# A change to a kernel

A Trainium2 kernel in raw Bass. Each change is traced through the code before it is run; then its result is given, and at the end why.

## The inputs

The reference program's inputs, by name, type and shape:

~~~text
L0_attn_x: float32 [1, 4096, 256]
L0_attn_W_in: float32 [4384, 256]
L0_attn_b_in: float32 [4384]
L0_attn_conv_w: float32 [2304, 4]
L0_attn_dt_bias: float32 [32]
L0_attn_A_log: float32 [32]
L0_attn_D: float32 [32]
L0_attn_norm_w: float32 [2048]
L0_attn_W_out: float32 [256, 2048]
L0_attn_b_out: float32 [256]
L0_ffn_w_gate: float32 [16, 256]
L0_ffn_w1_e: float32 [16, 128, 256]
L0_ffn_w3_e: float32 [16, 128, 256]
L0_ffn_w2_e: float32 [16, 256, 128]
L0_ffn_w1_s: float32 [256, 256]
L0_ffn_w3_s: float32 [256, 256]
L0_ffn_w2_s: float32 [256, 256]
L1_attn_Wq: float32 [256, 256]
L1_attn_gq: float32 [256]
L1_attn_bq: float32 [256]
L1_attn_Wk: float32 [256, 256]
L1_attn_gk: float32 [256]
L1_attn_bk: float32 [256]
L1_attn_Wv: float32 [256, 256]
L1_attn_gv: float32 [256]
L1_attn_bv: float32 [256]
L1_attn_Wp: float32 [256, 256]
L1_attn_bp: float32 [256]
L1_ffn_Wg: float32 [8, 256]
L1_ffn_W1: float32 [8, 512, 256]
L1_ffn_W2: float32 [8, 512, 256]
L1_ffn_W3: float32 [8, 256, 512]
~~~

## The kernel

This version passes the check below. Parts that the changes do not touch are left out, as marked.

~~~python
import numpy as np
import concourse.bass as bass
from concourse import mybir
from contextlib import ExitStack
F32 = mybir.dt.float32
I32 = mybir.dt.int32
ALU = mybir.AluOpType
ACT = mybir.ActivationFunctionType
AX = mybir.AxisListType
ds = bass.ds
P = 128
S, D = 4096, 256
T = S // P
KD = D // P
# ... lines 15 to 18 left out
H, HP, N = 32, 64, 128
INTER = H * HP
CH = INTER // P
CC = CH + 2
TAPS = 4
TB = 2
BLK = TB * P
NB = S // BLK
NQ = 4
HQ = H // NQ
CQ = CH // NQ
GW = HQ * HP
STEPS = TB * NQ
# ... lines 32 to 34 left out
SSD_EPS = 1e-5
E0, K0, F0, GR0, TG0 = 16, 4, 128, 4, 2
E1, K1, F1 = 8, 2, 512
# ... lines 38 to 45 stand in the diff
HD = 16
BN_EPS = 1e-5
V_TH, SHARP = 1.0, 4.0
# ... lines 49 to 62 left out
def reached(eng, sem, step, ring=0, per=1):
# ... lines 64 to 66 left out
def landed(eng, sems, step, ring=0):
# ... lines 68 to 72 left out
        self.eng, self.sem, self.count = eng, sem, 0
# ... lines 74 to 81 left out
def tokens(dram, t, n=1):
# ... lines 83 to 104 left out
def constants(nc, top, sem):
    sb = lambda n, s, d=F32: top.enter_context(nc.sbuf_tensor(n, s, d))
# ... lines 107 to 109 left out
        "before": sb("before", [P, P]),
        "ones": sb("ones", [P, P]),
    }
    zeroed, built = sem("const_zeroed"), sem("const_built")
    with nc.Block() as block:
        @block.gpsimd
        def _(pool):
# ... lines 117 to 119 left out
            nc.gpsimd.memset(k["ones"][:], 1.0).then_inc(zeroed, 1)
            pool.wait_ge(zeroed, 4)
            for name, op, fill in (("ident", ALU.not_equal, 1.0), ("upto", ALU.is_ge, 0.0),
                                   ("before", ALU.is_gt, 0.0)):
                nc.gpsimd.affine_select(out=k[name][:], in_=k[name][:], compare_op=op, fill=fill, base=0,
                                        pattern=[[1, P]], channel_multiplier=-1).then_inc(built, 1)
            pool.wait_ge(built, 3)
    return k
def norm_phase(nc, sem, tag, k, xs, x_dram, xnT, rows, w_small, small, ns, loads, stats=None, blank=None):
    ctx = ExitStack()
    sb = lambda n, s, d=F32: ctx.enter_context(nc.sbuf_tensor(tag + n, s, d))
    ps = lambda n: ctx.enter_context(nc.psum_tensor(tag + n, [P, GT], F32))
    with ctx:
# ... lines 133 to 144 left out
        with nc.Block() as block:
            @block.sync
            def _(sp):
# ... lines 148 to 152 left out
                def step(s):
                    g = s.back(1)
                    if g.inside(NG):
                        reached(sp, s_xn, g)
                        sp.dma_start(tokens(rows, g.n * BIG, BIG), xn[:, g.slot(4)]).then_inc(s_row[g.slot(4)], 16)
# ... lines 158 to 218 left out
            def _(pe):
                def step(s):
# ... lines 221 to 237 left out
                    if q.inside(NG):
                        reached(pe, s_qc, q, 1)
                        reached(pe, s_pc, q)
                        for u in range(BIG):
                            ins = nc.tensor.transpose(q_ps[:, u * P:(u + 1) * P],
# ... lines 243 to 249 stand in the diff
    with ctx:
        sc, masked, sel, wgt, rank, pos, tmp = (sb(n, [P, T, e_n]) for n in (
            "sc", "masked", "sel", "wgt", "rank", "pos", "rtmp"))
        cmp = sb("cmp", [P, T, e_n, e_n])
        gs, grank, pair, gcmp = (sb(n, [P, T, GR0]) for n in ("gs", "grank", "pair", "gsel")) if groups else (None,) * 4
# ... lines 255 to 260 stand in the diff
        posf = sb("posf", [P, T, k_n])
        gates = sb("gates", [P, T, k_n])
        tokid, rowid = sb("tokid", [P, T], I32), sb("rowid", [P, T, k_n], I32)
        ji, jf = sb("ji", [1, nt], I32), sb("jf", [1, nt])
        ecmp = sb("ecmp", [1, nt, e_n])
        ef = sb("ef", [1, nt])
        if table is not None:
            padid, fill = sb("padid", [P, nt], I32), sb("fill", [P, nt, PAY], I32)
# ... lines 269 to 272 left out
        s_iota, s_pad, s_zero, s_zeroed = (sem(tag + n) for n in ("iotas", "pads", "filled", "table_filled"))
        W = T * e_n
        with nc.Block() as block:
            @block.scalar
            def _(act):
                if groups:
                    nc.scalar.activation(sc[:], small[:, :, 0:e_n], ACT.Sigmoid).then_inc(s_sc, 1)
                else:
                    nc.scalar.activation(sc[:], small[:, :, 0:e_n], ACT.Copy).then_inc(s_sc, 1)
# ... lines 282 to 286 left out
            def _(pe):
                pe.wait_ge(s_sel, 1)
                nc.tensor.matmul(within[:, 0:W], k["before"][:], sel[:].rearrange("p t e -> p (t e)"),
                                 start=True, stop=True)
                nc.tensor.matmul(totals[:, 0:W], k["ones"][:], sel[:].rearrange("p t e -> p (t e)"),
                                 start=True, stop=True).then_inc(s_pre, 1)
                if extra:
                    extra["tensor"](pe)
            @block.gpsimd
            def _(pool):
                for buf in (gpc, cmp) if groups else (cmp,):
# ... lines 298 to 304 stand in the diff
                    pool.wait_ge(s_pad, 2)
                    nc.gpsimd.tensor_copy(fill[:, :, 2], padid[:]).then_inc(s_zero, 1)
                if extra:
                    extra["gpsimd"](pool)
            @block.sync
            def _(sp):
                if table is not None:
                    sp.wait_ge(s_zero, 1)
                    sp.dma_start(table.rearrange("(p a) b -> p a b", p=P), fill[:]).then_inc(s_zeroed, 16)
# ... lines 314 to 319 stand in the diff
                v = nc.vector
                def ranks(dst, src, n, buf):
                    for e in range(n):
                        one = src[:, :, e:e + 1]
                        if e + 1 < n:
                            ins = v.tensor_tensor(buf[:, :, e + 1:, e], one.to_broadcast([P, T, n - 1 - e]), src[:, :, e + 1:], ALU.is_ge)
                        if e:
                            ins = v.tensor_tensor(buf[:, :, :e, e], one.to_broadcast([P, T, e]), src[:, :, :e], ALU.is_gt)
# ... lines 328 to 373 left out
                link(v.tensor_tensor_scan(endt[:], k["ones"][:, 0:e_n], ntf[:], 0.0, ALU.mult, ALU.add))
                link(v.tensor_tensor(base[:], endt[:], ntf[:], ALU.subtract))
                link(v.tensor_tensor(pos[:], incl[:], tot, ALU.subtract))
                link(v.tensor_tensor(pos[:], pos[:], within[:, 0:W].rearrange("p (t e) -> p t e", e=e_n), ALU.add))
                link(v.scalar_tensor_tensor(pos[:], middle(base[:], T), float(P), pos[:], ALU.mult, ALU.add))
                for q in range(k_n):
# ... lines 380 to 383 left out
                link(v.tensor_copy(posi[:], posf[:]))
                dve.wait_ge(s_iota, 3)
                if table is not None:
# ... lines 387 to 393 stand in the diff
                link(v.tensor_scalar(etab[:], ef[:], float(e_n - 1), None, ALU.min))
                if extra:
                    extra["vector"](dve)
def scatter_slots(pool, posi, pay, table, tiles, k_n, s_scat):
    for t in tiles:
        for q in range(k_n):
            pool.indirect_dma_start(table, bass.IndirectOffsetOnAxis(posi[:, t, q:q + 1], 0),
                                    pay[:, t, q, :], None).then_inc(s_scat, 16)
def decay_work(nc, ctx, sem, k, small, bias_dt, a_log, dt, tabs, acum_dram, eacum_dram, w_out, norm_col, s_weights, big):
    sb = lambda n, s, d=F32: ctx.enter_context(nc.sbuf_tensor(n, s, d))
# ... lines 404 to 416 left out
    half = lambda ap, n: ap[:, n * T // 2:(n + 1) * T // 2, :]
    def gpsimd(pool):
        v = nc.gpsimd
        link = Chain(pool, s_ch)
# ... lines 421 to 432 left out
        link = Chain(dve, s_rec)
# ... lines 434 to 448 left out
        link = Chain(dve, s_ch2)
# ... lines 450 to 457 left out
    def scalar(act):
# ... lines 459 to 471 left out
        nc.scalar.activation(tabs[:, :, 1:3, :].rearrange("p t a h -> p t (a h)"),
                             tabs[:, :, 1:3, :].rearrange("p t a h -> p t (a h)"), ACT.Exp).then_inc(s_exp, 1)
# ... lines 474 to 478 left out
            ins = nc.tensor.matmul(tot_ps[n][:], k["ones"][:], flat[:, n * cols:(n + 1) * cols], start=True, stop=True)
# ... lines 480 to 485 left out
    def sync(sp):
# ... lines 487 to 489 left out
        for b in range(1, VB):
            sp.dma_start(acum_dram.rearrange("t q b h l -> (t q) b h l")[:, b, :, 0:b * VW],
                         far[:, :, 0:b * VW].to_broadcast([P, HQ, b * VW])).then_inc(s_st, 16)
# ... lines 493 to 503 left out
class Events:
    def __init__(self, sem, per, base=0):
        self.sem, self.per, self.base = sem, per, base
    def wait(self, eng, i, n):
        value = i * self.per + n + self.base
        if value > 0:
            eng.wait_ge(self.sem, value)
DEPTH = 2
def slots(body):
    for n in range(NB * NQ + DEPTH):
        def at(lag):
            i, q = divmod(n - lag, NQ)
# ... lines 516 to 522 stand in the diff
    PW = BLK + OLD
    with ctx:
        cv = sb("cv", [P, 6, BLK])
        hT = sb("hT", [P, CC, BLK])
        cT = sb("cT", [P, BLK])
        gT = sb("gT", [P, 2 * CQ, BLK])
# ... lines 529 to 534 left out
        er = sb("er", [P, TB, HQ, P])
        y1 = sb("y1", [P, GW])
        hdd = sb("hdd", [P, 2, GW])
# ... lines 538 to 543 stand in the diff
        xrow = sb("xrow", [P, TB, K0, RW])
        bank = lambda n: ctx.enter_context(nc.psum_tensor("m_" + n, [P, GT], F32))
        hp, gp, up, tr, out_ps = [bank("hp0"), bank("hp1")], bank("gp"), bank("up"), bank("tr"), bank("out")
        yt = [bank("yt0"), bank("yt1")]
        ev = lambda name, per, base=0: Events(sem("m_" + name), per, base)
        conv_of = lambda c: c + 2 if c < CH else c - CH
        chunk_of = lambda n: n - 2 if n >= 2 else CH + n
        hproj, heva, tapped = ev("h_projected", CC), ev("h_kept", CC), ev("tapped", CC * OLD)
        silued = ev("silued", CC // 2)
        gproj, gkept = ev("g_projected", CH), ev("g_kept", CH)
        turned, turn_kept = ev("turned", CC), ev("turn_kept", CC)
        ta_done, tb_done, c_copied = ev("sums_copied", 1), ev("decays_copied", 1), ev("c_copied", 1)
        exped, mixed, scaled = ev("exped", STEPS), ev("mixed", STEPS), ev("c_scaled", STEPS)
        off, upd, diag = ev("off_done", STEPS), ev("update_done", STEPS), ev("diag_done", STEPS)
        y3d, gated = ev("y3_done", STEPS), ev("gated", STEPS)
# ... lines 559 to 565 stand in the diff
        s_scat = [sem.lasting(f"m_scattered{n}") for n in range(TB)]
        s_row = [sem(f"m_token_rows{n}") for n in range(TB)]
        s_bias, s_init, s_dve = (sem("m_" + n) for n in ("tap_bias", "init", "bias_chain"))
        rows_e = eacum_dram.rearrange("t h l -> t (h l)")
        def fresh(q):
            first = [0, 1] if q == 0 else []
            own = [conv_of(q * CQ + c) for c in range(CQ)]
            soon = first + own[:2]
            return soon + [None] * (4 - len(soon)), own[2:]
        with nc.Block() as block:
            @block.sync
            def _(sp):
                def token_rows(i, t):
                    if i:
                        sp.wait_ge(s_scat[t], i * (K0 * 16))
                    row = tokens(rows, i * TB + t)
                    sp.dma_start(xrow[:, t, :, 0:D], row.to_broadcast([P, K0, D])).then_inc(s_row[t], 16)
                    sp.dma_start(xrow[:, t, :, D:RW].bitcast(I32), pay[:, i * TB + t]).then_inc(s_row[t], 16)
                def body(w, u, v):
# ... lines 585 to 593 left out
                    for t in range(TB):
# ... lines 595 to 597 left out
                        sp.dma_start(ar[:, s % 4].rearrange("p h l -> p (h l)"),
                                     src.unsqueeze(1).to_broadcast([VB, VW, HQ * P])).then_inc(s_ar[s % 4], 16)
# ... lines 600 to 605 left out
                sp.sem_inc(s_mo, 16)
                slots(body)
                sp.wait_ge(s_mo, NB * 16 + 16)
# ... lines 609 to 615 stand in the diff
                    s = q * TB + t
                    pool.wait_ge(s_er[t], (i * NQ + q) * 16 + 16)
                    c_copied.wait(pool, i, 1)
                    g.tensor_tensor(er[:, t], er[:, t], middle(cT[:, t * P:(t + 1) * P], HQ), ALU.mult).then_inc(scaled.sem, 1)
                def weigh(i, q, t):
                    s = q * TB + t
                    turn_kept.wait(pool, i, 2 + (q + 1) * CQ)
# ... lines 623 to 633 left out
                def add_squares(i, q, t):
                    s = q * TB + t
                    if q == 0:
                        return
# ... lines 638 to 643 stand in the diff
                        for n in range(q * TB, q * TB + TB):
                            t, r = divmod(n, K0)
                            if r == 0:
                                pool.wait_ge(s_row[t], i * 32 + 32)
                            pool.indirect_dma_start(by_slot, bass.IndirectOffsetOnAxis(posi[:, i * TB + t, r:r + 1], 0),
                                                    xrow[:, t, r, :], None).then_inc(s_scat[t], 16)
                    if u:
# ... lines 651 to 654 left out
                        weigh(i, q, 1)
                        age(i, q, 0)
# ... lines 657 to 665 stand in the diff
            @block.scalar
            def _(act):
                a = nc.scalar.activation
                act.wait_ge(s_bias, 1)
                def first_tap(i, n):
# ... lines 671 to 673 left out
                    a(cv[:, n % 6, :], hp[n % 2][:, OLD:PW], ACT.Identity, bias=bsum[:, c:c + 1],
                      scale=conv[:, c, OLD:TAPS]).then_inc(heva.sem, 1)
                def silu(i, q, pair):
                    n = pair * 2
                    tapped.wait(act, i, (n + 2) * OLD)
                    if pair:
                        y3d.wait(act, i, (q + 1) * TB - STEPS)
                    else:
                        turned.wait(act, i, 2 - CC)
                        c_copied.wait(act, i, 0)
                    a(hT[:, n:n + 2, :], cv[:, n % 6:n % 6 + 2, :], ACT.Silu).then_inc(silued.sem, 1)
                def gate(i, q, c):
                    gproj.wait(act, i, q * CQ + c + 1)
                    outd.wait(act, i, (q - 1) * TB)
                    squared.wait(act, i, (q - 1) * TB)
                    cc = q * CQ + c
                    a(gT[:, q % 2 * CQ + c, :], gp[:, 0:BLK], ACT.Silu, bias=bias[:, cc:cc + 1]).then_inc(gkept.sem, 1)
                def square(i, q, t):
                    s = q * TB + t
                    gated.wait(act, i, s + 1)
                    src = gT[:, q % 2 * CQ:(q % 2 + 1) * CQ, t * P:(t + 1) * P]
                    if q:
# ... lines 696 to 702 stand in the diff
                    act.wait_ge(s_ar[s % 4], (i * 2 + s // 4) * 16 + 16)
                    ta_done.wait(act, i, 1)
                    for h in range(HQ):
                        row = ar[:, s % 4, h, :]
                        ins = a(row, row, ACT.Exp, bias=ta[:, t, q * HQ + h:q * HQ + h + 1])
                    ins.then_inc(exped.sem, 1)
                def body(w, u, v):
# ... lines 710 to 714 left out
                    for c in range(CQ):
# ... lines 716 to 721 left out
                        if c == 1 and v:
                            square(*v, 1)
# ... lines 724 to 727 left out
                    if v and v[1] == NQ - 1:
                        i = v[0]
                        outd.wait(act, i, STEPS)
                        act.wait_ge(s_mo, i * 16 + 16)
# ... lines 732 to 741 stand in the diff
                v_ = nc.vector
                link = Chain(dve, s_dve)
                b, w_ = bias[:, CH:CH + CC], lambda j: conv[:, :, j]
# ... lines 745 to 766 left out
                def mix(i, q, t):
                    s = q * TB + t
                    exped.wait(dve, i, s + 1)
                    turn_kept.wait(dve, i, 1)
                    v_.scalar_tensor_tensor(ar[:, s % 4], ar[:, s % 4], 3.0e38, middle(gm[:, t, :], HQ),
                                            ALU.min, ALU.mult).then_inc(mixed.sem, 1)
                def keep(i, q, c):
# ... lines 774 to 777 left out
                    v_.tensor_tensor(hdt[:, q % 2, :, c * P:(c + 1) * P].rearrange("p t (h d) -> p t h d", d=HP),
                                     tr[:, 0:BLK].rearrange("p (t h d) -> p t h d", t=TB, d=HP),
                                     dt[:, ds(i * TB, TB), 2 * cc:2 * cc + 2].unsqueeze(3)
                                     .to_broadcast([P, TB, 2, HP]), ALU.mult).then_inc(turn_kept.sem, 1)
# ... lines 782 to 787 left out
                def finish(i, q, t):
# ... lines 789 to 797 left out
                    gkept.wait(dve, i, (q + 1) * CQ)
                    gg = gT[:, q % 2 * CQ:(q % 2 + 1) * CQ, t * P:(t + 1) * P]
                    v_.tensor_tensor(gg, gg, y1[:].rearrange("p (c l) -> p c l", l=P), ALU.mult).then_inc(gated.sem, 1)
                def body(w, u, v):
                    soon, late = fresh(w[1]) if w else ([None] * 4, [])
                    if w and w[1] == 0:
                        exped.wait(dve, w[0], 0)
                        v_.tensor_copy(ta[:], tabs[:, ds(w[0] * TB, TB), 0, :]).then_inc(ta_done.sem, 1)
                    if u and u[1] == 0:
# ... lines 807 to 812 left out
                        v_.tensor_copy(tb[:], tabs[:, ds(i * TB, TB), 1:3, :]).then_inc(tb_done.sem, 1)
                        src = tr[:, 0:BLK].rearrange("p (t c) -> p t c", t=TB)
                        turned.wait(dve, i, 1)
                        v_.tensor_tensor(gm[:], src, middle(k["upto"][:], TB), ALU.mult).then_inc(turn_kept.sem, 1)
                        turned.wait(dve, i, 2)
                        upd.wait(dve, i, 0)
                        v_.tensor_copy(btok[:], src).then_inc(turn_kept.sem, 1)
# ... lines 820 to 840 left out
            def _(pe):
                mm = nc.tensor.matmul
# ... lines 843 to 856 left out
                def turn(i, n):
                    turn_kept.wait(pe, i, n)
                    silued.wait(pe, i, n // 2 + 1 if n >= 2 else 1)
                    for t in range(TB):
                        rows = slice(t * P, (t + 1) * P)
# ... lines 862 to 866 left out
                def from_state(i, q, t):
# ... lines 868 to 871 left out
                    for h in range(HQ):
                        hc, c = (q * HQ + h) * HP, h // 2
                        half = slice(h % 2 * HP, (h % 2 + 1) * HP)
# ... lines 875 to 877 left out
                def update(i, q, t):
# ... lines 879 to 881 left out
                    mm(up[:], btok[:, t, :], hdd[:, s % 2], start=True, stop=True).then_inc(upd.sem, 1)
                def inside(i, q, t):
                    s = q * TB + t
                    mixed.wait(pe, i, s + 1)
                    for h in range(HQ):
                        c = h // 2
                        half = slice(h % 2 * HP, (h % 2 + 1) * HP)
                        ins = mm(yt[s % 2][half, c * P:(c + 1) * P], hdt[:, q % 2, t, h * HP:(h + 1) * HP], ar[:, s % 4, h, :],
                                 start=False, stop=True, skip_group_check=True)
                    ins.then_inc(diag.sem, 1)
                def project_out(i, q, t):
# ... lines 893 to 896 left out
                    for c in range(CQ):
                        cc = q * CQ + c
# ... lines 899 to 904 stand in the diff
                        turn(u[0], 0)
                    for c in range(CQ):
# ... lines 907 to 910 left out
                        if soon[c] is not None:
                            project(w[0], soon[c])
                        if u:
                            if u[1] == 1 and c == 0:
                                ss_kept.wait(pe, u[0], 0)
                            turn(u[0], 2 + u[1] * CQ + c)
# ... lines 917 to 922 left out
                        inside(*u, 0)
                    if w:
# ... lines 925 to 946 stand in the diff
    def load(q, e, s):
        q.dma_start(wup[:, :, e * nu:(e + 1) * nu], up[:, :, e * nu:(e + 1) * nu]).then_inc(s, 16)
        q.dma_start(wdn[:, e * nd:(e + 1) * nd], down[:, e * nd:(e + 1) * nd]).then_inc(s, 16)
    return load
def expert_phase(nc, sem, tag, k, rows, table, by_slot, etab, wup, wdown, e_n, f, nt, y_dram, load):
    ctx = ExitStack()
    sb = lambda n, s, d=F32: ctx.enter_context(nc.sbuf_tensor(tag + n, s, d))
    ps = lambda n, w=GT: ctx.enter_context(nc.psum_tensor(tag + n, [P, w], F32))
    FC = f // P
# ... lines 956 to 962 stand in the diff
        sil = sb("sil", [P, 2, f])
        hid = sb("hid", [P, 2, f])
# ... lines 965 to 971 stand in the diff
        d_ps = [ps("d0"), ps("d1")] if UB == 1 else [ps("d0")] * 2
        RD = 2 if UB == 1 else 1
        s_w = sem(f"{tag}weights")
        s_tab, s_rest = sem(f"{tag}first_entries"), sem(f"{tag}entries")
        s_xg = [sem.lasting(f"{tag}gathered{n}") for n in range(XR)]
        s_y = [sem.lasting(f"{tag}y_scattered{n}") for n in range(YR)]
# ... lines 978 to 980 left out
        with nc.Block() as block:
            @block.sync
            def _(sp):
                def row_tile(n):
                    if n >= XR:
                        sp.wait_ge(s_y[(n - XR) % YR], (n - XR) // YR * 16 + 16)
                    sp.dma_start(xg[:, n % XR, :], by_slot[n * P:(n + 1) * P, :]).then_inc(s_xg[n % XR], 16)
# ... lines 988 to 1000 left out
                sp.dma_start(tab[:, 0:U, :], entries[:, 0:U, :]).then_inc(s_tab, 16)
                for n in range(e_n):
# ... lines 1003 to 1005 left out
                    if n == 0:
                        for t in range(U, nt, U):
                            sp.dma_start(tab[:, t:t + U, :], entries[:, t:t + U, :]).then_inc(s_rest, 16)
                sp.wait_ge(s_w, 32 * e_n)
            @block.gpsimd
            def _(pool):
                def gather(n):
                    if n in (0, U):
                        pool.wait_ge(s_tab if n == 0 else s_rest, 16 if n == 0 else (nt // U - 1) * 16)
                    if n >= XR:
                        pool.wait_ge(s_xt, n - XR + 1)
# ... lines 1017 to 1028 stand in the diff
                for r in range(YR):
                    pool.wait_ge(s_y[r], nt // YR * 16)
            @block.scalar
            def _(act):
                def step(s):
                    a = s.back(1)
                    if a.inside(nt):
# ... lines 1036 to 1045 left out
            def _(dve):
                v = nc.vector
                def step(s):
# ... lines 1049 to 1061 left out
                    if c.inside(nt):
                        reached(dve, s_dn, c)
                        landed(dve, s_y, c, YR)
                        v.tensor_copy(y[:, c.slot(YR), :], d_ps[c.slot(2)][:, 0:D]).then_inc(s_yk, 1)
                pipeline(nt, 3, step)
            @block.tensor
            def _(pe):
# ... lines 1069 to 1073 left out
                def step(s):
# ... lines 1075 to 1101 left out
                    if d.inside(nt):
# ... lines 1103 to 1109 left out
                pipeline(nt, 3, step)
def join_phase(nc, sem, xs, x_dram, mo_dram, ss, b_out, xnT, w13s, w2s, y_dram, stats):
    ctx = ExitStack()
# ... lines 1113 to 1119 stand in the diff
        yg = sb("yg", [P, BIG, K0, D])
        sil, hs = sb("sil", [P, FSC, GT]), sb("hs", [P, 2, FSC, GT])
        h1, h3 = [ps(f"h1{c}") for c in range(FSC)], [ps(f"h3{c}") for c in range(FSC)]
# ... lines 1123 to 1128 left out
        with nc.Block() as block:
            @block.sync
            def _(sp):
                def step(s):
                    if s.inside(T):
# ... lines 1134 to 1137 left out
                        sp.dma_start(yg[:, r:r + 1].rearrange("p t k d -> p t (k d)"),
                                     tokens(by_token, s.n)).then_inc(s_yg[r], 16)
# ... lines 1140 to 1154 left out
            def _(act):
                act.wait_ge(s_v, 1)
                nc.scalar.activation(rs[:], ss[:], ACT.Sqrt).then_inc(s_std, 1)
# ... lines 1158 to 1163 left out
            def _(dve):
# ... lines 1165 to 1167 left out
                v.tensor_scalar(ss[:], ss[:], 1.0 / INTER, SSD_EPS, ALU.mult, ALU.add).then_inc(s_v, 1)
                dve.wait_ge(s_std, 1)
                v.reciprocal(ss[:], rs[:]).then_inc(s_rs, 1)
# ... lines 1171 to 1226 left out
def attn_phase(nc, sem, k, xs, xnT, w_qkv, w_p, bn_g, bn_b, bp, s_weights, n_weights, posi, pay, table):
    ctx = ExitStack()
    sb = lambda n, s, d=F32: ctx.enter_context(nc.sbuf_tensor("a_" + n, s, d))
    R = 3 * KD
    SCALE = HD ** -0.5
    with ctx:
# ... lines 1233 to 1240 left out
        bank = [ctx.enter_context(nc.psum_tensor(f"a_bank{n}", [P, GT], F32)) for n in range(8)]
# ... lines 1242 to 1247 left out
        with nc.Block() as block:
            @block.gpsimd
            def _(pool):
                nc.gpsimd.memset(mask[:], 1.0).then_inc(s_m, 1)
                m3 = mask[:].rearrange("p (h d) -> p h d", d=HD)
                for n, (op, base, sign) in enumerate(((ALU.is_ge, 0, 1), (ALU.is_ge, HD - 1, -1))):
                    pool.wait_ge(s_m, n + 1)
                    nc.gpsimd.affine_select(out=m3, in_=m3, compare_op=op, fill=0.0, base=base,
                                            pattern=[[-sign * HD, P // HD], [0, HD]], channel_multiplier=sign).then_inc(s_m, 1)
# ... lines 1257 to 1259 left out
                pool.wait_ge(s_scat, T * K1 * 16)
# ... lines 1261 to 1309 left out
            def _(act):
# ... lines 1311 to 1319 left out
                def v_step(s):
                    if s.inside(NG):
                        reached(act, s_vt, s, 2)
                        for c in range(KD):
                            r = 2 * KD + c
                            ins = nc.scalar.activation(vs[:, s.slot(2), c, :], raw[:, r, ds(s.n * GT, GT)], ACT.Sigmoid,
                                                       bias=a_b[:, r:r + 1], scale=a_s[:, r:r + 1])
# ... lines 1327 to 1330 left out
                def o_step(s):
                    if s.inside(NG):
                        reached(act, s_o, s, 2)
                        reached(act, s_qk, s, 2)
                        for c in range(KD):
                            for dst, r in ((qk, c), (kk, KD + c)):
                                ins = nc.scalar.activation(dst[:, s.slot(2), c, :], raw[:, r, ds(s.n * GT, GT)], ACT.Sigmoid,
                                                           bias=a_b[:, r:r + 1], scale=a_s[:, r:r + 1])
# ... lines 1339 to 1402 left out
def last_phase(nc, sem, xs, y_dram, out):
    ctx = ExitStack()
    sb = lambda n, s, d=F32: ctx.enter_context(nc.sbuf_tensor("l_" + n, s, d))
    by_token = y_dram[0:S * K1, :].rearrange("(s k) d -> s (k d)", k=K1)
    with ctx:
# ... lines 1408 to 1412 left out
        with nc.Block() as block:
            @block.scalar
            def _(act):
                for g in range(NG):
                    if g >= 4:
                        act.wait_ge(s_y, g - 3)
                    act.dma_start(yg[:, g % 4].rearrange("p t k d -> p t (k d)"),
                                  tokens(by_token, g * BIG, BIG)).then_inc(s_yg[g % 4], 16)
# ... lines 1421 to 1437 left out
def program(nc, x, w_proj, b_proj, b_dt, conv_w, dt_bias, a_log, d_col, norm_col, w_out, b_out,
            w_small0, w_dt, w13, w2, w13_s, w2_s, w_qkv, w_p, bn_g, bn_b, bp, w_gate1, w12, w3, out):
    dram = lambda n, s, d=F32: nc.dram_tensor(n, s, d, kind="Internal").ap()
    rows = dram("xn_rows", (S, D))
# ... lines 1442 to 1448 stand in the diff
        sb0 = lambda ctx: (lambda n, s, d=F32: ctx.enter_context(nc.sbuf_tensor(n, s, d)))
        k = constants(nc, top, sem)
        sb = sb0(top)
        xpad = sb("xnT", [P, KD, TAPS - 1 + S])
        xnT = xpad[:, :, TAPS - 1:]
        posi0, posi1 = sb("posi0", [P, T, K0], I32), sb("posi1", [P, T, K1], I32)
        pay0, pay1 = sb("pay0", [P, T, K0, TAG], I32), sb("pay1", [P, T, K1, PAY], I32)
        etab0, etab1 = sb("etab0", [1, NT0], I32), sb("etab1", [1, NT1], I32)
        b_out_sb = sb("b_out_sb", [P, D])
        ss = sb("ss", [P, T])
# ... lines 1459 to 1465 stand in the diff
            bias, conv, dcol, ncol = sb("bias", [P, CH + CC]), sb("conv", [P, CC, TAPS]), sb("dcol", [P, CH]), sb("ncol", [P, CH])
# ... lines 1467 to 1472 stand in the diff
                    xs = sb("xs0", [P, T, D])
                    wsm = sb("wsm0", [P, KD, P])
# ... lines 1475 to 1484 stand in the diff
                            nc.vector.memset(wsm[:], 0.0).then_inc(s_z, 1)
# ... lines 1486 to 1495 stand in the diff
                            sp.dma_start(wsm[:, :, 0:E0], w_small0).then_inc(s_sm, 16)
                            sp.dma_start(wsm[:, :, E0:SM0], w_dt).then_inc(s_sm, 16)
                            sp.wait_ge(s_sm, 32)
                    pairs = ((bias, b_proj), (conv, conv_w), (dcol, d_col), (ncol, norm_col),
                             (bias_dt[:, 0, :], row(b_dt)), (bias_dt[:, 1, :], row(dt_bias)), (alog, row(a_log)))
                    loads = [lambda sp, d=d, s=s: sp.dma_start(d if isinstance(d, bass.AP) else d[:], s).then_inc(s_w0, 16)
                             for d, s in pairs]
                    with Semaphores(nc, sem) as own:
# ... lines 1504 to 1512 stand in the diff
            load = expert_loads(wup, w13, wdn, w2, 2 * F0, F0 // P * D)
            with Semaphores(nc, sem) as own:
                expert_phase(nc, own, "e0_", k, None, None, by_slot0, etab0, wup, wdn, E0, F0, NT0, y0, load)
# ... lines 1516 to 1520 left out
        with ExitStack() as e:
# ... lines 1522 to 1538 left out
            with Semaphores(nc, sem) as own:
                join_phase(nc, own, xs, x, mo, ss, b_out_sb, xnT, w13s, w2s, y0, stats1)
        with ExitStack() as e:
            small = sb0(e)("small1", [P, T, E1])
            with Semaphores(nc, sem) as own:
                norm_phase(nc, own, "n1_", k, xs, None, xnT, rows, wsm1, small, E1, [], stats1)
            with Semaphores(nc, sem) as own:
                route_phase(nc, own, "r1_", k, small, E1, K1, NT1, False, posi1, pay1, etab1, table1)
        with Semaphores(nc, sem) as own:
            attn_phase(nc, own, k, xs, xnT, wqkv, wp, g_sb, b_sb, bp_sb, s_w1, 6, posi1, pay1, table1)
        with ExitStack() as e:
# ... lines 1550 to 1552 left out
            with Semaphores(nc, sem) as own:
                expert_phase(nc, own, "e1_", k, rows, table1, None, etab1, wup, wdn, E1, F1, NT1, y1, load)
        with Semaphores(nc, sem) as own:
# ... lines 1556 to 1593 left out
~~~

## The check

Each version is built for the chip and then run in the instruction-level simulator with its race detector on. The run must end, and the outputs must be finite and agree with the reference within bounds. A version can fail by a data race, a semaphore race, a deadlock, NaN or inf, wrong values, a read of memory that it has not written, or a refusal by the build. The simulator fills memory that was never written with NaN and refuses most reads of bytes that still belong to an earlier tile.

## Change 1, to the kernel above

~~~diff
--- before.py
+++ after.py
@@ -38,8 +38,10 @@
 PAY = 3
 TAG = 2
 RW = D + TAG
+BLANK = 3
 NT0 = S * K0 // P + E0
 NT1 = S * K1 // P + E1
+SPARE = NT0 * P
 FS = 256
 SM0 = E0 + H
 N_LOADS = 7
@@ -243,7 +245,7 @@
                                                       proj[:, q.slot(2), u * P:(u + 1) * P], k["ident"][:])
                         ins.then_inc(s_q, 1)
                 pipeline(NG, 3, step)
-def route_phase(nc, sem, tag, k, small, e_n, k_n, nt, groups, posi, pay, etab, table=None, extra=None):
+def route_phase(nc, sem, tag, k, small, e_n, k_n, nt, groups, posi, pay, etab, table=None, extra=None, s_blank=None):
     ctx = ExitStack()
     sb = lambda n, s, d=F32: ctx.enter_context(nc.sbuf_tensor(tag + n, s, d))
     ps = lambda n: ctx.enter_context(nc.psum_tensor(tag + n, [P, GT], F32))
@@ -255,6 +257,7 @@
         gpc = sb("gcmp", [P, T, GR0, GR0]) if groups else None
         row = sb("row", [P, T])
         onesT = k["ones"][:, 0:T]
+        first_row = SPARE if table is None else 0
         incl = sb("incl", [P, T, e_n])
         cnt, ntf, endt, base = (sb(n, [P, e_n]) for n in ("cnt", "ntf", "endt", "base"))
         nti = sb("nti", [P, e_n], I32)
@@ -298,7 +301,7 @@
                     nc.gpsimd.memset(buf[:], 0.0).then_inc(s_cz, 1)
                 nc.gpsimd.iota(tokid[:], pattern=[[P, T]], base=0, channel_multiplier=1).then_inc(s_iota, 1)
                 nc.gpsimd.iota(ji[:], pattern=[[1, nt]], base=0, channel_multiplier=0).then_inc(s_iota, 1)
-                nc.gpsimd.iota(rowid[:], pattern=[[P * k_n, T], [1, k_n]], base=0, channel_multiplier=k_n).then_inc(s_iota, 1)
+                nc.gpsimd.iota(rowid[:], pattern=[[P * k_n, T], [1, k_n]], base=first_row, channel_multiplier=k_n).then_inc(s_iota, 1)
                 if table is not None:
                     nc.gpsimd.iota(padid[:], pattern=[[1, nt]], base=S * k_n, channel_multiplier=nt).then_inc(s_pad, 1)
                     nc.gpsimd.memset(fill[:], 0).then_inc(s_pad, 1)
@@ -314,6 +317,7 @@
                     sp.wait_ge(s_zeroed, 16)
                 if extra:
                     extra["sync"](sp)
+                    sp.wait_ge(s_blank, 16)
             @block.vector
             def _(dve):
                 link = Chain(dve, s_ch)
@@ -387,7 +391,10 @@
                     link(v.tensor_copy(pay[:, :, :, 0], bcast(tokid[:], k_n)))
                 last = pay.shape[3] - 1
                 link(v.tensor_copy(pay[:, :, :, last - 1].bitcast(F32), gates[:]))
-                link(v.tensor_copy(pay[:, :, :, last], rowid[:]))
+                if table is not None:
+                    link(v.tensor_copy(pay[:, :, :, last], rowid[:]))
+                else:
+                    link(v.tensor_tensor(pay[:, :, :, last], rowid[:], posi[:], ALU.subtract))
                 link(v.tensor_copy(jf[:], ji[:]))
                 link(v.tensor_tensor(ecmp[:], middle(endt[0:1, :], nt), bcast(jf[:], e_n), ALU.is_le))
                 link(v.tensor_reduce(ef[:], ecmp[:], AX.X, ALU.add))
@@ -516,7 +523,7 @@
             return (i, q) if 0 <= i < NB else None
         body(at(0), at(1), at(2))
 def ssd_phase(nc, sem, k, xpad, w_proj, w_out, bias, conv, d_col, dt, tabs, acum_dram, eacum_dram, ss, mo_dram,
-              rows, posi, pay, by_slot, s_blank):
+              rows, posi, pay, by_slot):
     ctx = ExitStack()
     sb = lambda n, s, d=F32: ctx.enter_context(nc.sbuf_tensor("m_" + n, s, d))
     OLD = TAPS - 1
@@ -538,6 +545,7 @@
         state = sb("state", [P, INTER])
         sq = sb("sq", [P, 2, CQ, P])
         sqacc = sb("sqacc", [P, TB, CQ, P])
+        sqf = sb("sqf", [P, TB, P])
         bsum, wsum = sb("bsum", [P, CC]), sb("wsum", [P, OLD, CC])
         early = sb("early", [P, OLD, CC])
         mo = sb("mo", [P, TB, D])
@@ -559,7 +567,7 @@
         grown, hddd, aged = ev("state_grown", STEPS), ev("hdd_done", STEPS), ev("state_aged", STEPS)
         squared, summed = ev("squared", STEPS), ev("squares_summed", STEPS - TB)
         outd, mok = ev("out_done", STEPS), ev("mo_kept", 1)
-        ss_done, ss_kept = ev("ss_done", 1), ev("ss_kept", 1)
+        ss_done, ss_kept, folded = ev("ss_done", 1), ev("ss_kept", 1), ev("squares_folded", 2 * TB)
         s_ar = [sem(f"m_rows_loaded{n}") for n in range(4)]
         s_er = [sem(f"m_decay_rows_loaded{n}") for n in range(TB)]
         s_mo = sem("m_mo_stored")
@@ -609,7 +617,6 @@
             @block.gpsimd
             def _(pool):
                 g = nc.gpsimd
-                pool.wait_ge(s_blank, 32)
                 g.memset(state[:], 0.0).then_inc(s_init, 1)
                 pool.wait_ge(s_init, 1)
                 def scale(i, q, t):
@@ -638,6 +645,13 @@
                     squared.wait(pool, i, s + 1)
                     summed.wait(pool, i, s - 3)
                     g.tensor_tensor(sqacc[:, t], sqacc[:, t], sq[:, s % 2], ALU.add).then_inc(summed.sem, 1)
+                def fold_squares(i, t):
+                    summed.wait(pool, i, STEPS - 2 * TB + t + 1)
+                    half = sqacc[:, t, 0:CQ // 2]
+                    g.tensor_tensor(half, half, sqacc[:, t, CQ // 2:CQ], ALU.add).then_inc(folded.sem, 1)
+                    folded.wait(pool, i, 2 * t + 1)
+                    ss_done.wait(pool, i, 0)
+                    g.tensor_tensor(sqf[:, t], sqacc[:, t, 0], sqacc[:, t, 1], ALU.add).then_inc(folded.sem, 1)
                 def body(w, u, v):
                     if w:
                         i, q = w
@@ -657,9 +671,13 @@
                         scale(i, q, 1)
                     if v:
                         add_squares(*v, 1)
+                        if v[1] == NQ - 1:
+                            fold_squares(v[0], 1)
                     if u:
                         age(i, q, 1)
                         add_squares(i, q, 0)
+                        if q == NQ - 1:
+                            fold_squares(i, 0)
                 slots(body)
                 for t in range(TB):
                     pool.wait_ge(s_scat[t], NB * K0 * 16)
@@ -696,7 +714,7 @@
                         summed.wait(act, i, s - 3)
                         a(sq[:, s % 2], src, ACT.Square).then_inc(squared.sem, 1)
                     else:
-                        ss_done.wait(act, i, 0)
+                        folded.wait(act, i, 0)
                         a(sqacc[:, t], src, ACT.Square).then_inc(squared.sem, 1)
                 def exps(i, q, t):
                     s = q * TB + t
@@ -732,10 +750,12 @@
                         a(mo[:].rearrange("p t d -> p (t d)"), out_ps[:], ACT.Copy).then_inc(mok.sem, 1)
                         mok.wait(act, i, 1)
                         act.dma_start(tokens(mo_dram, i * TB, TB), mo[:]).then_inc(s_mo, 16)
+                    if u:
+                        square(*u, 0)
+                    if v and v[1] == NQ - 1:
+                        i = v[0]
                         ss_done.wait(act, i, 1)
                         a(ss[:, ds(i * TB, TB)], tr[:, BLK:BLK + TB], ACT.Copy).then_inc(ss_kept.sem, 1)
-                    if u:
-                        square(*u, 0)
                 slots(body)
             @block.vector
             def _(dve):
@@ -899,6 +919,13 @@
                         ins = mm(out_ps[:, t * D:(t + 1) * D], gT[:, q % 2 * CQ + c, t * P:(t + 1) * P], w_out[:, cc, :],
                                  start=s == 0 and c == 0, stop=cc == CH - 1, skip_group_check=True)
                     ins.then_inc(outd.sem, 1)
+                def add_up(i):
+                    folded.wait(pe, i, 2 * TB)
+                    turn_kept.wait(pe, i + 1 if i + 1 < NB else i, 2 + CQ if i + 1 < NB else CC)
+                    ss_kept.wait(pe, i, 0)
+                    for t in range(TB):
+                        ins = mm(tr[:, BLK + t:BLK + t + 1], sqf[:, t, :], k["ones"][:, 0:1], start=True, stop=True)
+                    ins.then_inc(ss_done.sem, 1)
                 def body(w, u, v):
                     soon, late = fresh(w[1]) if w else ([None] * 4, [])
                     if u and u[1] == 0:
@@ -925,22 +952,13 @@
                         project(w[0], late[1])
                     if v:
                         project_out(*v, 1)
-                        if v[1] == NQ - 1:
-                            i = v[0]
-                            summed.wait(pe, i, STEPS - TB)
-                            if u:
-                                turn_kept.wait(pe, u[0], 2 + CQ)
-                            else:
-                                turn_kept.wait(pe, i, CC)
-                            for t in range(TB):
-                                for c in range(CQ):
-                                    ins = mm(tr[:, BLK + t:BLK + t + 1], sqacc[:, t, c, :], k["ones"][:, 0:1],
-                                             start=c == 0, stop=c == CQ - 1)
-                            ins.then_inc(ss_done.sem, 1)
                     if u:
                         from_state(*u, 1)
                         update(*u, 1)
                         inside(*u, 1)
+                    if v and v[1] == NQ - 1:
+                        add_up(v[0])
+                    if u:
                         project_out(*u, 0)
                 slots(body)
 def expert_loads(wup, up, wdn, down, nu, nd):
@@ -956,7 +974,7 @@
     UB = max(1, 2 * f // GT)
     with ctx:
         sorted_rows = by_slot is not None
-        U, XR, LAG, YR = 12, 12 if sorted_rows else 6, 7, 6 if sorted_rows else 4
+        U, XR, LAG, YR = 12, 12 if sorted_rows else 6, 3 if sorted_rows else 7, 6 if sorted_rows else 4
         tab = None if sorted_rows else sb("tab", [P, nt, PAY], I32)
         xg = sb("xg", [P, XR, RW if sorted_rows else D])
         xgT = sb("xgT", [P, 2, KD, P])
@@ -965,7 +983,9 @@
         hidT = sb("hidT", [P, 2, f])
         y = sb("y", [P, YR, D])
         gate_of = lambda n: xg[:, n % XR, D:D + 1] if sorted_rows else tab[:, n, 1:2].bitcast(F32)
-        row_of = lambda n: xg[:, n % XR, D + 1:RW].bitcast(I32) if sorted_rows else tab[:, n, 2:3]
+        slot_id, target = (sb("slot_id", [P, nt], I32), sb("target", [P, nt], I32)) if sorted_rows else (None, None)
+        row_of = lambda n: target[:, n:n + 1] if sorted_rows else tab[:, n, 2:3]
+        s_slots, s_target = sem(f"{tag}slot_id_rows"), sem(f"{tag}targets")
         x_ps = ps("x_ps")
         u_ps = [[ps(f"u{r}{b}") for b in range(UB)] for r in range(2)]
         h_ps = ps("h_ps")
@@ -1017,12 +1037,23 @@
                         pool.wait_ge(s_xg[n % XR], n // XR * 16)
                     pool.indirect_dma_start(xg[:, n % XR, :], None, rows,
                                             bass.IndirectOffsetOnAxis(tab[:, n, 0:1], 0)).then_inc(s_xg[n % XR], 16)
+                def aim(n):
+                    pool.wait_ge(s_xg[n % XR], n // XR * 16 + 16)
+                    nc.gpsimd.tensor_tensor(target[:, n:n + 1], xg[:, n % XR, D + 1:RW].bitcast(I32), slot_id[:, n:n + 1],
+                                            ALU.add).then_inc(s_target, 1)
                 def scatter(n):
                     pool.wait_ge(s_yk, n + 1)
+                    if sorted_rows:
+                        pool.wait_ge(s_target, n + 1)
                     pool.indirect_dma_start(y_dram, bass.IndirectOffsetOnAxis(row_of(n), 0),
                                             y[:, n % YR, :], None).then_inc(s_y[n % YR], 16)
+                if sorted_rows:
+                    nc.gpsimd.iota(slot_id[:], pattern=[[P, nt]], base=0, channel_multiplier=1).then_inc(s_slots, 1)
+                    pool.wait_ge(s_slots, 1)
                 for n in range(nt + LAG):
-                    if n < nt and not sorted_rows:
+                    if n < nt and sorted_rows:
+                        aim(n)
+                    elif n < nt:
                         gather(n)
                     if n >= LAG:
                         scatter(n - LAG)
@@ -1113,7 +1144,7 @@
     sb = lambda n, s, d=F32: ctx.enter_context(nc.sbuf_tensor("j_" + n, s, d))
     ps = lambda n: ctx.enter_context(nc.psum_tensor("j_" + n, [P, GT], F32))
     FSC = FS // P
-    by_token = y_dram[0:S * K0, :].rearrange("(s k) d -> s (k d)", k=K0)
+    by_token = y_dram[SPARE:SPARE + S * K0, :].rearrange("(s k) d -> s (k d)", k=K0)
     with ctx:
         rs = sb("rs", [P, T])
         xr, mr, acc, part = sb("xr", [P, BIG, D]), sb("mr", [P, BIG, D]), sb("acc", [P, 2, D]), sb("part", [P, 2, D])
@@ -1442,7 +1473,7 @@
     acum, eacum = dram("acum_rows_dram", (T, NQ, VB, HQ, P)), dram("eacum_rows_dram", (T, H, P))
     mo = dram("ssd_out", (S, D))
     by_slot0, table1 = dram("rows_by_slot0", (NT0 * P, RW)), dram("table1", (NT1 * P, PAY), I32)
-    y0, y1 = dram("y_rows0", (S * K0 + NT0 * P, D)), dram("y_rows1", (S * K1 + NT1 * P, D))
+    y0, y1 = dram("y_rows0", (SPARE + S * K0, D)), dram("y_rows1", (S * K1 + NT1 * P, D))
     row = lambda ap: ap.partition_broadcast(P)
     with ExitStack() as top:
         sem = lambda n: top.enter_context(nc.semaphore(n))
@@ -1459,7 +1490,6 @@
         s_w0, s_w1, s_blank = sem("layer0_weights"), sem("layer1_weights"), sem("slots_blanked")
         with ExitStack() as ssd:
             sb = sb0(ssd)
-            blank_row, blank_tag = sb("blank_row", [P, 1, D]), sb("blank_tag", [P, NT0, TAG], I32)
             dt = sb("dt", [P, T, H])
             tabs = sb("tabs", [P, T, 3, H])
             wpj, wo = sb("wpj", [P, KD, (CH + CC) * P]), sb("wo", [P, CH, D])
@@ -1467,6 +1497,7 @@
             with ExitStack() as pre:
                 sb = sb0(pre)
                 small = sb("small0", [P, T, SM0])
+                blank_rows = sb("blank_rows", [P, 1, BLANK * RW])
                 bias_dt, alog = sb("bias_dt", [P, 2, H]), sb("alog", [P, H])
                 with ExitStack() as first:
                     sb = sb0(first)
@@ -1475,10 +1506,9 @@
                     s_sm, s_z = sem("small0_weights"), sem("small0_zeroed")
                     s_bs = sem("blank_set")
                     def blank(q):
-                        slots_of = by_slot0.rearrange("(p a) w -> p a w", p=P)
-                        q.wait_ge(s_bs, 3)
-                        q.dma_start(slots_of[:, :, 0:D], blank_row[:].to_broadcast([P, NT0, D])).then_inc(s_blank, 16)
-                        q.dma_start(slots_of[:, :, D:RW].bitcast(I32), blank_tag[:]).then_inc(s_blank, 16)
+                        q.wait_ge(s_bs, 1)
+                        q.dma_start(by_slot0.rearrange("(p a c) w -> p a (c w)", p=P, c=BLANK),
+                                    blank_rows[:].to_broadcast([P, NT0 // BLANK, BLANK * RW])).then_inc(s_blank, 16)
                     with nc.Block() as block:
                         @block.vector
                         def _(dve):
@@ -1486,10 +1516,7 @@
                             nc.vector.memset(xpad[:, :, 0:TAPS - 1], 0.0)
                         @block.gpsimd
                         def _(pool):
-                            nc.gpsimd.memset(blank_row[:], 0.0).then_inc(s_bs, 1)
-                            nc.gpsimd.memset(blank_tag[:, :, 0:1], 0).then_inc(s_bs, 1)
-                            nc.gpsimd.iota(blank_tag[:, :, 1:2], pattern=[[1, NT0], [0, 1]], base=S * K0,
-                                           channel_multiplier=NT0).then_inc(s_bs, 1)
+                            nc.gpsimd.memset(blank_rows[:], 0.0).then_inc(s_bs, 1)
                         @block.sync
                         def _(sp):
                             sp.wait_ge(s_z, 1)
@@ -1504,9 +1531,9 @@
                         norm_phase(nc, own, "n0_", k, xs, x, xnT, rows, wsm, small, SM0, loads, blank=blank)
                 with ExitStack() as e, Semaphores(nc, sem) as own:
                     route_phase(nc, own, "r0_", k, small, E0, K0, NT0, True, posi0, pay0, etab0, None,
-                                decay_work(nc, e, own, k, small, bias_dt, alog, dt, tabs, acum, eacum, wo, ncol, s_w0, ((wo, w_out), (wpj, w_proj))))
+                                decay_work(nc, e, own, k, small, bias_dt, alog, dt, tabs, acum, eacum, wo, ncol, s_w0, ((wo, w_out), (wpj, w_proj))), s_blank)
             with Semaphores(nc, sem) as own:
-                ssd_phase(nc, own, k, xpad, wpj, wo, bias, conv, dcol, dt, tabs, acum, eacum, ss, mo, rows, posi0, pay0, by_slot0, s_blank)
+                ssd_phase(nc, own, k, xpad, wpj, wo, bias, conv, dcol, dt, tabs, acum, eacum, ss, mo, rows, posi0, pay0, by_slot0)
         with ExitStack() as e:
             sb = sb0(e)
             wup, wdn = sb("wup0", [P, KD, E0 * 2 * F0]), sb("wdn0", [P, E0 * D])
~~~

### Trace

1. Inventory of the diff.
- Constants: `BLANK = 3`, `SPARE = NT0 * P`. NT0 = 4096·4/128 + 16 = 144, so SPARE = 18432.
- `route_phase`: new `s_blank`, `rowid` iota base, SP wait, and `pay` last column becomes `rowid - posi` when `table is None`.
- `ssd_phase`: drops `s_blank`, adds `sqf` and `folded`. Pool gets `fold_squares`, ACT waits `folded` and moves the `ss` copy, and PE gets `add_up` later in the slot (bank `tr`).
- `expert_phase`: LAG 3, `slot_id`, `target`, `s_slots`, `s_target`, `aim`.
- `join_phase` and `y0`: rows shifted by SPARE.
- Program: `blank_rows` replaces `blank_row`/`blank_tag`, with one blanking DMA.

2. Row arithmetic. Layer 0 passes `None` for `table`, so `rowid` runs from 18432 to 34815. The tag is `rowid - posi`, and the expert phase adds `slot_id[p, n] = 128n + p`. The tile load takes `by_slot[n * P:(n + 1) * P, :]`, so partition p of tile n is slot 128n + p, and a scattered row lands in the slot given by `posi`. The sum is therefore SPARE + original row. A blank slot has tag 0, so its target is its slot, 0 to 18431. Both ranges fit `(SPARE + S * K0, D)` = 34816 rows. Targets within one DMA are distinct. `by_token` reads rows 18432 to 34815, which are exactly the real targets. Layer 1 keeps `first_row` 0 and `tab[:, n, 2:3]`.

3. Is the integer subtraction safe on the Vector engine? The Trainium skill's Vector page says integers are converted to fp32 and exact below 2^24. All values stay below 34816. `posi` is written by an earlier `link(v.tensor_copy(posi[:], posf[:]))`, and `dve.wait_ge(s_iota, 3)` precedes the read of `rowid`. Shapes are [P, T, K0] on all three operands. The GpSimd addition uses three int32 [P, 1] operands in SBUF. Legal and exact.

4. Blanking. 18432 rows split as p = 128, a = 48, c = 3, giving [128, 48, 774]. The source is `[P, 1, BLANK * RW]` = [128, 1, 774], broadcast to 48. The shapes match. Descriptors number about 6144 over 16 engines, far under 65,535. One memset increments `s_bs` to 1 and the DMA waits for 1. The DMA adds 16, and SP waits `s_blank` for 16.
Could `blank_rows` be released while the DMA reads it? It is allocated in `pre`, and the SP wait sits in `route_phase`, also inside `pre`. Could the scatters in `ssd_phase` overtake it? The routing Block ends only after SP's wait and the SSD Block begins afterwards. The issuing call of `blank` is in lines left out; it takes a queue argument as before. The zero bits give gate 0.0 and tag 0, so all columns of each row are written.

5. Fold order on Pool. With u = (i, 3), slot 4i+4 runs `add_squares(i, 3, 0)` and then `fold_squares(i, 0)`. With v = (i, 3), slot 4i+5 runs the t = 1 pair. `summed` has 6 per block: q = 3, t = 0 is the fifth, t = 1 the sixth. The wait is `STEPS - 2 * TB + t + 1` = 5 and 6. Agreement.
`folded` goes 4i+1, 4i+2 for t = 0 and 4i+3, 4i+4 for t = 1. The middle wait is 4i+1 or 4i+3, so the second addition reads a finished `half`. CQ = 4, so 0:2 plus 2:4, then 0 plus 1, covers all four chunks.

6. Reuse of `sqacc` and `sqf`. ACT's `square(i, 0, t)` waits `folded` ≥ 4i, after both folds of block i−1. PE no longer reads `sqacc`, so the removed `ss_done` wait is not needed there. `sqf[:, t]` is rewritten after `ss_done` ≥ i, meaning `add_up(i-1)` ended. For i = 0 the wait is zero and omitted; for i = 15 it is 15. PE waits `folded` ≥ 4i+4 before reading. All closed.

7. Bank `tr`. In slot 4i+5, u = (i+1, 0). `add_up(i)` waits `turn_kept` for (i+1, 6): two special turns plus four chunks, all evacuated by DVE. On the last block it waits (15, 18). The two matmuls write columns 256 and 257 with `start=True`, each a single group; clearing the bank's bits harms nothing because nothing else accumulates there.
Can a later transpose write the bank while ACT reads it? The next turn is in slot 4i+6 with u = (i+1, 1), c = 0, guarded by `ss_kept.wait(pe, u[0], 0)` = i+1. DVE reads of `tr` need a later turn, so they cannot meet ACT's read either. The line guarding this is unchanged and still falls after `add_up`.

8. Is there a cycle in slot 4i+5? ACT issues `square(*v, 1)` at c == 1, then `square(*u, 0)`, then the `ss` copy. `square(u, 0)` waits `gated` for u, t = 0 and `folded` ≥ 4(i+1). The fold of v, t = 1 waits on `squared(v, 1)`, already issued by ACT, and on old counts of `ss_done`. Pool's predecessors, `age(i, q, 0)` and `scale(i, q, 1)`, serve the u part and precede the fold.
`gated` for u, t = 0 comes from `finish`, which rests on `inside(*u, 0)`, placed before `add_up` on PE. `add_up` waits Pool's fold, which does not wait on PE's later `project_out(u, 0)`. The later `age(i, q, 1)` comes after the fold on Pool, and the PE work for t = 1 comes before `add_up`. ACT's `ss` copy then waits `add_up`, whose inputs never wait on that copy. No cycle in the printed lines; some waits inside `weigh`, `age` and `from_state` are left out.

9. End slots. n = 64: u = (15, 3), Pool folds t = 0. n = 65: w and u are None, v = (15, 3), Pool folds t = 1, PE runs `add_up(15)` waiting 64, ACT skips `square(*u, 0)` and waits `ss_done` ≥ 16. PE increments once per block, 16 in all. Correct.

10. Expert ring. `aim(0)` waits `s_xg[0]` ≥ 16; `aim(12)` waits 32; `aim(143)` waits slot 11 ≥ 192. Row tile n+12 overwrites the slot only after the count of scatter n. Scatter n is issued after `pool.wait_ge(s_target, n + 1)`, so `aim(n)` has read its tag. The same chain keeps later increments of `s_xg` out of that wait. The Skill's GPSIMD page warns that consecutive Pool instructions are no barrier between cores; `s_slots` ≥ 1 is waited before `slot_id` is read, and `s_target` before the DMA reads offsets.

11. Does LAG 3 stall? At iteration n, Pool aims tile n, whose load needs scatter n−12; Pool has already issued n−4. At n = 12 scatters 0 to 8 are issued. Scatter n−3 needs only tile n−3's result, and the six-slot `y` ring needs scatter c−6. The tail runs to n = 146, scattering tile 143; each `s_y` ends at 24·16 = 384, matching `nt // YR * 16`. For the unsorted phase LAG is 7 and `gather` still runs through `elif n < nt`.

12. Space. In `ssd_phase`, 2176 bytes leave and 1024 enter. Inside `pre` the net is 3096 − 2176 = 920 bytes; that total cannot be formed from the printed lines. The expert phase gains 1152 bytes after the SSD buffers are freed. Three semaphores are added within scoped sets.

13. Weighing. The riskiest new access is the PE write to `tr[:, BLK + t]` in its later position, followed by ACT's later read; `turn_kept` at (i+1, 6) closes the front and `ss_kept.wait(pe, u[0], 0)` before the next turn closes the back. The tag difference resolves exactly, and the `xg` read is protected through `s_target` and `s_y`. Residual doubt lies in unseen waits and the small growth in `pre`. The forecast is that the version passes.

Verdict before the run: it passes the check (chance of passing: 88 in 100).

### Result

The version passed the check. It also gave the right result on a Trainium2 chip.

## Why change 1 passed

A near version failed with a data race:

~~~text
RaceCondition: Single-core race (core 0)
WRITE(y_rows0) without proper synchronization with prior op WRITE(y_rows0) that updates e0_y_scattered3 to 368, but this WRITE only waited on e0_y_scattered3 >= 352. Both are SDMA packets (numbered per (queue, engine) ring, over the whole run, in the order their producers registered them): prior is packets on SWDGE queue 0 (qPoolDynamic) engines 0,1,2,3,4,5,6,7,8,9,10,11,12,13,14,15 (#263 on engine 0); current is packets on SWDGE queue 0 (qPoolDynamic) engines 0,1,2,3,4,5,6,7,8,9,10,11,12,13,14,15 (#264 on engine 0): the two DMAs spray these bytes over their engines differently (or the simulat [cut]
[cut]
~~~

From that version to this one (the hunks that bear on the fault; one other is left out):

~~~diff
--- before.py
+++ after.py
@@ -40,7 +40,7 @@
 RW = D + TAG
 BLANK = 3
-SPARE = 1
 NT0 = S * K0 // P + E0
 NT1 = S * K1 // P + E1
+SPARE = NT0 * P
 FS = 256
 SM0 = E0 + H
@@ -392,5 +392,8 @@
                 last = pay.shape[3] - 1
                 link(v.tensor_copy(pay[:, :, :, last - 1].bitcast(F32), gates[:]))
-                link(v.tensor_copy(pay[:, :, :, last], rowid[:]))
+                if table is not None:
+                    link(v.tensor_copy(pay[:, :, :, last], rowid[:]))
+                else:
+                    link(v.tensor_tensor(pay[:, :, :, last], rowid[:], posi[:], ALU.subtract))
                 link(v.tensor_copy(jf[:], ji[:]))
                 link(v.tensor_tensor(ecmp[:], middle(endt[0:1, :], nt), bcast(jf[:], e_n), ALU.is_le))
@@ -981,5 +984,7 @@
         y = sb("y", [P, YR, D])
         gate_of = lambda n: xg[:, n % XR, D:D + 1] if sorted_rows else tab[:, n, 1:2].bitcast(F32)
-        row_of = lambda n: xg[:, n % XR, D + 1:RW].bitcast(I32) if sorted_rows else tab[:, n, 2:3]
+        slot_id, target = (sb("slot_id", [P, nt], I32), sb("target", [P, nt], I32)) if sorted_rows else (None, None)
+        row_of = lambda n: target[:, n:n + 1] if sorted_rows else tab[:, n, 2:3]
+        s_slots, s_target = sem(f"{tag}slot_id_rows"), sem(f"{tag}targets")
         x_ps = ps("x_ps")
         u_ps = [[ps(f"u{r}{b}") for b in range(UB)] for r in range(2)]
@@ -1033,10 +1038,21 @@
                     pool.indirect_dma_start(xg[:, n % XR, :], None, rows,
                                             bass.IndirectOffsetOnAxis(tab[:, n, 0:1], 0)).then_inc(s_xg[n % XR], 16)
+                def aim(n):
+                    pool.wait_ge(s_xg[n % XR], n // XR * 16 + 16)
+                    nc.gpsimd.tensor_tensor(target[:, n:n + 1], xg[:, n % XR, D + 1:RW].bitcast(I32), slot_id[:, n:n + 1],
+                                            ALU.add).then_inc(s_target, 1)
                 def scatter(n):
                     pool.wait_ge(s_yk, n + 1)
+                    if sorted_rows:
+                        pool.wait_ge(s_target, n + 1)
                     pool.indirect_dma_start(y_dram, bass.IndirectOffsetOnAxis(row_of(n), 0),
                                             y[:, n % YR, :], None).then_inc(s_y[n % YR], 16)
+                if sorted_rows:
+                    nc.gpsimd.iota(slot_id[:], pattern=[[P, nt]], base=0, channel_multiplier=1).then_inc(s_slots, 1)
+                    pool.wait_ge(s_slots, 1)
                 for n in range(nt + LAG):
-                    if n < nt and not sorted_rows:
+                    if n < nt and sorted_rows:
+                        aim(n)
+                    elif n < nt:
                         gather(n)
                     if n >= LAG:
~~~

The easy place to break is the destination of padding rows in `scatter`. Blanked slots carry tag 0, and several scatters may be in flight together. Here `target` is the tag plus `slot_id`, so a blank slot writes its own row in 0 to 18431. A real slot's tag, `rowid[:], posi[:], ALU.subtract`, adds back to its row in 18432 to 34815. No row is named twice, within one DMA or across DMAs, and `by_token` reads only from `SPARE` on.

The near version had `SPARE = 1` and used the tag directly as the row, so every blank slot aimed at row 0 of `y_rows0`. Its message fits that: a scatter raising `e0_y_scattered3` to 368 (tile 135) was not awaited by another write that knew only 352 (tile 129). Packets #263 and #264 make tile 136 the likely second writer.

The deciding rule is in the Trainium skill, and the message fits it: being on one queue does not order two DMAs that write the same bytes; a completion wait between them does. The `y` ring gives that order only per slot, six tiles apart. The near version's effect on a chip was not run; its row 0 lies outside the rows that `by_token` should read.

The trace in hindsight. The forecast was right. Step 2 decided it: blank targets are their own slots, real targets start at 18432. It states distinctness only "within one DMA"; the same ranges also cover different DMAs, which is what the near version's race turned on. The trace never named that risk, and step 13 ranked the `tr` write first instead. Step 4 left the caller of `blank` unseen, step 8 left waits inside `weigh`, `age` and `from_state` unseen, and step 12 could not total the space in `pre`. The passing check settles those doubts for the build and the simulator; the reported chip run gave the right result.

To carry over. When a change alters where padding rows of an indirect scatter land, check that destinations are distinct across all scatters that may be in flight, as well as within one DMA, unless a completion wait orders them.
